# A change to a kernel

A Trainium2 kernel in Tile. Each change is traced through the code before it is run; then its result is given, and at the end why.

## The inputs

From the reference program:

~~~python
kernel_name = 'mk_seq_postln_d1_jaxref_r4_0c7530'
_drawn_inputs = setup_inputs
def setup_inputs(seed: int=0):
    np.random.seed(seed)
    _w = jnp.asarray
    def _L0_attn_setup():
        import jax, jax.numpy as jnp
        import numpy as np
        B, T, D = (1, 1024, 256)
        H, KD, VD = (16, 64, 64)
        MIN_THETA, MAX_THETA = (1.0, 10000.0)
        def _sin_cos(t, d, dtype):
            half = d // 2
            p = jnp.arange(half, dtype=dtype) / (half - 1)
            thetas = MIN_THETA * (MAX_THETA / MIN_THETA) ** p
            pos = jnp.arange(t, dtype=dtype)[:, None] / thetas[None, :]
            return (jnp.sin(pos), jnp.cos(pos))
        def _rope(x, sin, cos):
            d = x.shape[-1] // 2
            x_hi, x_lo = (x[..., :d], x[..., d:])
            y_lo = x_lo * cos + x_hi * sin
            y_hi = x_hi * cos - x_lo * sin
            return jnp.concatenate([y_lo, y_hi], axis=-1)
        key = jax.random.key(seed)
        k0, k1, k2 = jax.random.split(key, 3)
        x = jax.random.normal(k0, (B, T, D), dtype=jnp.float32)
        W_in = jax.random.normal(k1, ((2 * KD + VD) * H, D), dtype=jnp.float32) * 0.02
        b_in = jnp.zeros(((2 * KD + VD) * H,), dtype=jnp.float32)
        W_out = jax.random.normal(k2, (D, H * VD), dtype=jnp.float32) * 0.02
        b_out = jnp.zeros((D,), dtype=jnp.float32)
        return {'x': x, 'W_in': W_in, 'b_in': b_in, 'W_out': W_out, 'b_out': b_out}
    _L0_attn_in = _L0_attn_setup()
    def _L0_ffn_setup():
        import jax, jax.numpy as jnp
        import numpy as np
        N_EXPERTS = 16
        TOP_K = int(N_EXPERTS * 0.2)
        EPS = 1e-12
        key = jax.random.key(seed)
        ks = jax.random.split(key, 6)
        B, T, D, H, E = (4, 256, 256, 512, N_EXPERTS)
        x = jax.random.normal(ks[0], (B, T, D), dtype=jnp.float32)
        gate = jax.random.normal(ks[1], (D, E), dtype=jnp.float32)
        W1 = jax.random.normal(ks[2], (E, D, H), dtype=jnp.float32) * (1.0 / np.sqrt(D))
        b1 = jax.random.normal(ks[3], (E, H), dtype=jnp.float32) * 0.02
        W2 = jax.random.normal(ks[4], (E, H, D), dtype=jnp.float32) * (1.0 / np.sqrt(H))
        b2 = jax.random.normal(ks[5], (E, D), dtype=jnp.float32) * 0.02
        return {'x': x, 'gate': gate, 'W1': W1, 'b1': b1, 'W2': W2, 'b2': b2}
    _L0_ffn_in = _L0_ffn_setup()
    _d = {'L0_attn_x': _L0_attn_in['x'], 'L0_attn_W_in': _L0_attn_in['W_in'], 'L0_attn_b_in': _L0_attn_in['b_in'], 'L0_attn_W_out': _L0_attn_in['W_out'], 'L0_attn_b_out': _L0_attn_in['b_out'], 'L0_ffn_gate': _L0_ffn_in['gate'], 'L0_ffn_W1': _L0_ffn_in['W1'], 'L0_ffn_b1': _L0_ffn_in['b1'], 'L0_ffn_W2': _L0_ffn_in['W2'], 'L0_ffn_b2': _L0_ffn_in['b2']}
    _x0 = _d['L0_attn_x']
    _d['L0_attn_x'] = jax.random.normal(jax.random.fold_in(jax.random.key(seed), 1), (4, 1024, 256), dtype=_x0.dtype)
    del _x0
    return _d
def setup_inputs(seed=0):
    import zlib
    import numpy as np
    out = dict(_drawn_inputs(seed))
    spreads = {'L0_attn_b_in': (0.0, 0.1), 'L0_attn_b_out': (0.0, 0.1)}
    factors = {'L0_ffn_b1': 5.124, 'L0_ffn_b2': 3.541}
    for name, (base, spread) in spreads.items():
        noise = np.random.default_rng([zlib.crc32(name.encode()), seed]).standard_normal(out[name].shape)
        drawn = base * np.exp(spread * noise) if base else spread * noise
        out[name] = jnp.asarray(drawn.astype(out[name].dtype))
    for name, factor in factors.items():
        out[name] = (out[name] * factor).astype(out[name].dtype)
    return out
~~~

## The kernel

This version passes the check below. Parts that the changes do not touch are left out, as marked.

~~~python
from contextlib import ExitStack, nullcontext
import numpy as np
import concourse.bass as bass
import concourse.tile as tile
from concourse import mybir
from concourse._compat import with_exitstack
from concourse.bass import ds, ts
from concourse.masks import make_causal_mask, make_identity
FP = mybir.dt.float32
I32 = mybir.dt.int32
AF = mybir.ActivationFunctionType
ALU = mybir.AluOpType
AX = mybir.AxisListType
PSUM = bass.MemoryType.PSUM
SYNC = mybir.DependencyInfo(mybir.DependencyClass.Sync, mybir.DependencyReason.DATA)
NO_SYNC = mybir.DependencyInfo(mybir.DependencyClass.NoSync, mybir.DependencyReason.DATA)
P = 128
B, T, D = 4, 1024, 256
H, KD = 16, 64
NP = H // 2
HF = H * KD
DC = D // P
TC = T // P
NG = T // 512
NT = B * T
E, TOPK, FF = 16, 3, 512
FC = FF // P
NTC = NT // P
NTB = NT // 512
LN_EPS = 1e-5
GATE_EPS = 1e-12
BIG = 1e30
S_BITS = 8
S = 1 << S_BITS
SH = S // P
REG = NT // S
NBLK = E * (REG + 1) + 1
DX = D + 8
ID, GT, RK = D, D + 2, D + 5
# ... lines 40 to 42 left out
NHALF = (TOPK * NT + E * (P - 1)) // P - TOPK * NT // P
NHUSUAL = E // 2
NUSUAL = NL1 + NL2 + NHUSUAL
# ... lines 46 to 48 left out
WROW = B2_AT + D
SCALE = -0.125
DVE, ACT, PE = "dve", "act", "pe"
ALONE = ("bn_stats", "bn_aggr", "tensor_reduce", "reciprocal")
class Later:
    def __init__(self, engine, kind, todo, keep=lambda i: i):
        self.engine, self.kind, self.todo, self.keep = engine, kind, todo, keep
    def __getattr__(self, name):
        op = getattr(self.engine, name)
        def later(*args, **kw):
            n = max(int(np.prod(a.shape[1:])) for a in args if hasattr(a, "shape"))
            if self.kind == ACT:
                us = 0.15 + n / 1200
            elif name.startswith("bn"):
                us = 0.07 + n / 960
            else:
                us = 0.18 + n / (360 if name == "tensor_tensor_scan" else 960)
            self.todo.append(
                (self.kind, us, name in ALONE, lambda: self.keep(op(*args, **kw)))
            )
        return later
def layernorm(dve, act, pool, acc, n, eps_t):
    stats = pool.tile([P, n, 6], FP, tag="ln_stats", name="ln_stats", bufs=1)
    mv = pool.tile([P, n, 2], FP, tag="ln_mv", name="ln_mv", bufs=1)
    rstd = pool.tile([P, n], FP, tag="ln_rstd", name="ln_rstd", bufs=1)
    off = pool.tile([P, n], FP, tag="ln_off", name="ln_off", bufs=1)
# ... lines 75 to 86 left out
def attention(
    tc, ap_, ident, eps_t, zero, router, sums, v_d,
    x, xT, w_qk, w_v, b_qk, b_v, w_outT, b_out, cos_t, sin_t,
):
    nc = tc.nc
    with ExitStack() as ctx:
        def pool(name, bufs, **kw):
            return ctx.enter_context(tc.tile_pool(name=name, bufs=bufs, **kw))
# ... lines 95 to 112 left out
        def load_x(b, g):
            xts[b, g] = xp.tile([P, DC, 512], FP, tag="xT", name="xT")
            return nc.sync.dma_start(out=xts[b, g], in_=xT_v[b, :, :, ts(g, 512)])
        def load_acc(b):
            accs[b] = ap_.tile([P, TC, DX], FP, tag="acc", name="acc")
            late(nc.sync.dma_start(out=accs[b][:, :, :D], in_=x_v[b]))
        wqk, wv, wo = {}, {}, {}
        def load_qk(n):
            wqk[n] = wp.tile([P, DC, 2, P], FP, tag="wqk", name="wqk")
            return nc.sync.dma_start(out=wqk[n], in_=w_qk[n % NP])
        def load_v(n):
            wv[n] = wp.tile([P, DC, 2 * P], FP, tag="wv", name="wv")
            return nc.sync.dma_start(out=wv[n], in_=w_v[n % NP // 2])
        def load_o(n):
            wo[n] = wop.tile([P, D], FP, tag="wo", name="wo")
            return nc.sync.dma_start(out=wo[n], in_=w_outT[ts(n % NP, P)])
# ... lines 129 to 131 left out
        bqk = cp.tile([P, 2, NP], FP, tag="bqk")
        bv = cp.tile([P, NP], FP, tag="bv")
        cos = rp.tile([P, T], FP, tag="cos")
        sin = rp.tile([P, T], FP, tag="sin")
# ... lines 136 to 140 left out
        mask = cp.tile([P, 512], FP, tag="mask")
        nc.gpsimd.memset(mask[:, : 512 - P], 0.0)
        make_causal_mask(nc, mask[:, 512 - P :], BIG / SCALE)
        bo = cp.tile([P, D], FP, tag="bo")
        def load_rest():
            late(nc.sync.dma_start(out=bv, in_=b_v))
            late(nc.sync.dma_start(out=bo, in_=b_out.partition_broadcast(P)))
            load_acc(0)
        def load_router(dve):
            router.start(late, dve)
            for d in sums:
                late(nc.sync.dma_start(
                    out=d[NT:].rearrange("(p h) d -> p (h d)", p=P), in_=zero
                ))
        def residual(b, h):
            a = accs[b][:, ts(h, TC // 2), :D]
            after(nc.gpsimd.tensor_tensor(
                a, a, bo.unsqueeze(1).to_broadcast([P, TC // 2, D]), ALU.add,
            ), "divide")
        def store_x(b):
            nc.sync.dma_start(
                out=sums[0][ds(b * T, T)].rearrange("(c p) d -> p c d", p=P),
                in_=accs[b][:, :, :D],
            )
            late(nc.sync.dma_start(
                out=sums[1][ds(b * T, T)].rearrange("(p c) d -> p (c d)", p=P)
                .rearrange("p (k n) -> p k n", n=512),
                in_=zero.unsqueeze(1).to_broadcast([P, T * D // (P * 512), 512]),
            ))
        def normalise(b, small):
            layernorm(nc.vector, nc.scalar, small, accs[b], TC, eps_t)
            store_x(b)
        todo, spare, first, scatters = [], [], [], []
        def fill(kind, us, alone=False, port=0.0):
            t = 0.0
            while True:
                q = todo if todo and todo[0][0] == kind else spare if kind == DVE else []
                if not q:
                    break
                _, cost, single, go = q[0]
                start = t if single else max(t, port)
                if start + cost / 2 >= us or (alone and not single):
                    break
                t = start + cost
                q.pop(0)
                go()
        def behind_exp(i):
            return after(i, "exp")
        def scatter(k):
            for _ in range(min(k, len(scatters))):
                scatters.pop(0)()
        def batch_done(b):
            dve = Later(nc.vector, DVE, todo)
            layernorm(dve, Later(nc.scalar, ACT, todo, behind_exp), sp, accs[b], TC, eps_t)
            todo.append((ACT, 0.0, False, lambda: store_x(b)))
            rows = router.batch(b, accs[b], ps_s, "s", ps_s, "s", todo, behind_exp)
            todo.append((DVE, 0.0, True, lambda: scatters.extend(rows)))
            if b == B - 3:
                todo.append((DVE, 0.0, True, lambda: first.extend(
                    router.sure_list(Later(nc.vector, DVE, spare), 0, NL0)
                )))
        rot = {}
        raws, swps = {}, {}
        def project(n, i, g, kind=None):
            b, p = divmod(n, NP)
            if i == 0:
                half = rot[n, 0, g] = qkp.tile([P, 512], FP, tag=f"rotq{g}", name="rotq")
                part = raw = qkp.tile([P, 512], FP, tag="rawq", name="rawq")
                whole = True
            else:
                whole = (n, 1) in rot
                if not whole:
                    rot[n, 1] = qkp.tile([P, T], FP, tag="rotk", name="rotk")
                    raws[n] = qkp.tile([P, T], FP, tag="rawk", name="rawk", bufs=1)
                half, raw = rot[n, 1][:, ts(g, 512)], raws[n]
                part = raw[:, ts(g, 512)]
            ps = ps_s.tile([P, 512], FP, tag="s", name="pp")
# ... lines 218 to 230 left out
            if whole:
                if i == 0:
                    swp = swps[n, 0, g] = qkp.tile([P, 512], FP, tag="swq", name="swq")
                else:
                    swp = swps[n, 1] = qkp.tile([P, T], FP, tag="swk", name="swk", bufs=1)
                for r in range(4):
                    nc.sync.dma_start(out=swp[ts(r, 32), :], in_=raw[ts(r ^ 1, 32), :])
        def rotate(n, i, g=None):
            key = (n, i) if i else (n, i, g)
            swp, res = swps.pop(key), rot[key]
            eng = nc.vector if n == 0 and i else nc.gpsimd
            first = eng.tensor_tensor(
                swp, swp, cos if i else cos[:, ts(g, 512)], ALU.mult
            )
            if "divide" in order:
                after(first, "divide")
            eng.tensor_tensor(res, res, swp, ALU.add)
        def values(n, cc):
            b = n // NP
            v = vp.tile([P, 2, 2, P], FP, tag="v", name="v")
            ps = ps_s.tile([P, 2, 2 * P], FP, tag="s", name="vv")
# ... lines 252 to 259 left out
            if n // 2 not in vds:
                vds[n // 2] = v_d.tile([NG, 2, 32, 2, 4, 2 * P], FP, tag="v_d", name="v_d")
# ... lines 262 to 267 left out
        def spread(n, g, c=None):
            vr = vrp.tile([P, 16 if c is None else 8, P], FP, tag=f"v{g}{c}", name="vr")
            vrs[n, g, c] = vr
            v = vds[n // 2][g, n % 2]
            if c is not None:
                v = v[:, c : c + 1]
            for a in range(4):
                late(nc.sync.dma_start(out=vr[ts(a, 32)], in_=v.rearrange("q c k d -> q (c k d)")))
        probs = {}
        def scores(n, qcs, kind=None):
            k = rot[n, 1]
            parts = []
            for hh in range(2):
                pr = pp.tile([P, T], FP, tag="p", name="p")
# ... lines 282 to 285 left out
            for qc in qcs:
                w = (qc + 1) * P
                for k0 in range(0, w, 512):
                    n_k = min(512, w - k0)
                    for hh in range(2):
                        if qcs == (1, 0) and qc == 0:
                            s = parts[hh][4][:, 2 * P :]
                        else:
                            s = ps_s.tile([P, 512], FP, tag="s", name="s")
                        parts.append((qc, hh, k0, n_k, s))
                        nc.tensor.matmul(
                            s[:, :n_k], lhsT=rot[n, 0, qc // 4][ts(hh, KD), ts(qc % 4, P)],
# ... lines 298 to 300 left out
            for qc, hh, k0, n_k, s in parts:
                last = k0 + n_k == (qc + 1) * P
                m = sp.tile([P, 1], FP, tag=f"nmax{hh}", name="nmax")
# ... lines 304 to 313 left out
                if last:
                    pr = probs[n, qc, hh]
                    if hh == 0:
                        rsum = sp.tile([P, 2], FP, tag="rsum", name="rsum")
                        ends.append((qc, rsum))
                    order["exp"] = nc.scalar.activation(
                        pr, pr, AF.Exp, bias=m, scale=-1.0, accum_out=rsum[:, hh : hh + 1]
                    )
            return ends
        order = {}
        def after(i, kind):
            tc.add_manual_dep(i.ins, order[kind].ins.name, NO_SYNC, reason="issue order")
            return i
        def divide(n, ends, kind):
            for qc, rsum in ends:
                rinv = sp.tile([P, 2], FP, tag="rinv", name="rinv")
                order["inverse"] = after(nc.vector.reciprocal(rinv, rsum), kind)
                for hh in range(2):
                    pr = probs[n, qc, hh]
                    order["divide"] = router.behind = nc.gpsimd.tensor_scalar(
                        pr, pr, rinv[:, hh : hh + 1], 1.0, ALU.mult, ALU.mult
                    )
        turned = {}
        def turn(n, i, hh, h, kind):
            if n not in turned:
                turned[n] = (
                    tp.tile([P, 2, 4, 29, 32], FP, tag="first", name="t_first"),
                    tp.tile([P, 2, 4, 13, 32], FP, tag="last", name="t_last"),
                )
            n_j = min(4, i + 1 - 4 * h)
            order["turn"] = router.on_dve = after(nc.vector.transpose(
                turned[n][h][:, hh, :, ds(i - 4 * h, n_j, step=7 - 4 * h), :],
                probs[n, i, hh][:, ds(512 * h, n_j * P)].rearrange("p (j u q) -> p u j q", u=4, q=32),
            ), kind)
        st = {}
        def product(n, j):
            if j == TC - 1:
                st[n] = [ps_y.tile([P, 512], FP, tag="y", name="y_ps") for _ in range(4)]
# ... lines 352 to 355 left out
            for u in range(4):
                for hh in range(2):
                    for a in range(4):
                        if j == TC - 1 and a < u:
                            continue
                        nc.tensor.matmul(
                            st[n][a][ts(hh, KD), ds(32 * j, 32 * (TC - j))],
                            lhsT=v[ts(a, 32), c * 8 + 2 * u + jh % 2, ts(hh, KD)],
                            rhs=t[ts(a, 32), hh, u, ds(at, TC - j), :],
                            start=(j == TC - 1 and u == 0), stop=(j == 0 and u == 3),
                            skip_group_check=True,
                        )
        def close(n):
            p = n % NP
            yT = yp.tile([P, TC, 4, 32], FP, tag="yT")
            for a, y in enumerate(st.pop(n)):
                nc.scalar.activation(
                    yT[:, :, a, :], y[:, : 2 * P].rearrange("p (i q) -> p i q", q=32),
                    AF.Identity, bias=bv[:, p : p + 1],
                )
            st[n] = yT.rearrange("p i a q -> p (i a q)")
        def out(n, h):
            ps = ps_s.tile([P, 2, D], FP, tag="s", name="oo")
            for v in range(2):
                nc.tensor.matmul(
                    ps[:, v, :], lhsT=st[n][:, ts(2 * h + v, P)], rhs=wo[n],
                    start=True, stop=True,
                )
            return accs[n // NP][:, ds(2 * h, 2), :D], ps
        chunks = [(7,), (6,), (5,), (4,), (3, 2), (1, 0)]
        n_slots = len(chunks)
        n_pairs = B * NP
        for i, g in ((1, 0), (1, 1), (0, 1), (0, 0)):
            project(0, i, g)
# ... lines 390 to 394 left out
        def one_of(n):
            return 0 <= n < n_pairs
        with tc.manual_schedule(engines={mybir.EngineType.PE, mybir.EngineType.DVE}):
            for n in range(n_pairs + 2):
# ... lines 399 to 401 left out
                for k in range(n_slots):
                    here, before, ahead = (one_of(n + i) for i in (0, -1, 1))
                    part, ends, last = None, [], "scores"
                    if before:
                        scatter(1 if k == 0 else 2 if k == 2 and here else 0)
                        if k == 0:
                            fill(ACT, 4.0)
                    if k == 2:
                        fill(DVE, 2.2, port=0.9)
                        fill(ACT, 4.0)
                    if k == 1:
                        fill(DVE, 0.7, True)
                    if here:
                        ends = scores(n, chunks[k])
                    m, kk = divmod(n * n_slots + k - 2, n_slots)
                    rows = [(qc, h) for h in (1, 0) for qc in chunks[kk] if qc >= 4 * h]
                    def turns(last):
                        qc, h = rows.pop(0)
                        for hh in range(2 if one_of(m) else 0):
                            turn(m, qc, hh, h, last)
                            last = "turn"
                        return last
                    if k == 2:
                        last = turns(last)
                    if k == 5:
                        fill(DVE, 0.6, True)
                    if k in (2, 5) and ahead:
                        project(n + 1, 0, int(k == 2), last)
                        last = "part"
                    if k == 2 and before:
                        product(n - 1, 0)
                        close(n - 1)
                    if k == 4 and here:
                        product(n, 7)
                        product(n, 6)
                    if k in (0, 3, 4, 5) and one_of(n - 1 - (k == 0)):
                        part = out(n - 1 - (k == 0), (k - 3) % 4 if k else 3)
                    if k in (3, 5):
                        fill(PE, 0.5 if k == 3 else 2.7)
                    if k == 5 and here:
                        product(n, 5)
                    if k != 2:
                        last = turns(last)
                    if k == 0 and ahead:
                        project(n + 1, 1, 0, last)
                        last = "part"
                    if part:
                        a, ps = part
                        order["sum"] = after(nc.vector.tensor_tensor(a, ps, a, ALU.add), last)
                        last = "sum"
                    if k == 2:
                        fill(DVE, 0.8)
                    while rows:
                        last = turns(last)
                    if k == 1 and ahead:
                        project(n + 1, 1, 1, last)
                        fill(PE, 1.0)
                        last = "part"
                    if k == 5 and here:
                        scatter(1)
                    if n == n_pairs and k > 3:
                        fill(DVE, 9.0)
                    divide(n, ends, last)
                    if k in (3, 4) and n == n_pairs - 1:
                        scatter(2)
                    if k == 0 and one_of(n + 2) and n % 2 == 0:
                        late(load_v(n + 2))
                    if k == 0 and one_of(n):
                        spread(n, 1, 1)
                    if k == 1 and one_of(n):
                        late(load_o(n))
                        spread(n, 1, 0)
                        if one_of(n + 2):
                            late(load_qk(n + 2))
                    if k == 4 and one_of(n):
                        spread(n, 0)
                    if ahead:
                        if k == 2:
                            rotate(n + 1, 1)
                        elif k == 3:
                            rotate(n + 1, 0, 1)
                    if k == 0 and one_of(n):
                        rotate(n, 0, 0)
                    if k < 2 and before:
                        product(n - 1, 4 - 2 * k)
                        product(n - 1, 3 - 2 * k)
                    m = n + 2 - n % 2
                    if k in (3, 4) and one_of(m):
                        values(m, 2 * (n % 2) + k - 3)
                    if k in (1, 2) and n == 0:
                        values(0, k - 1)
                    if k in (0, 4):
                        if n < 2 and k == 4 * (1 - n):
                            residual(0, n)
                    if p == 0 and 0 < b < B and k in (0, 2):
                        residual(b, k // 2)
                    if k == 0 and p == 1 and 0 < b < B:
                        batch_done(b - 1)
                if b + 1 < B:
                    if p == NP - 1:
                        load_acc(b + 1)
                    if p == 4:
                        late(load_x(b + 1, 0))
                    if p == 6:
                        late(load_x(b + 1, 1))
            while todo:
                fill(todo[0][0], BIG)
            assert not spare
        return first, accs[B - 1], scatters, lambda small: normalise(B - 1, small)
class Router:
    def __init__(self, tc, ctx, ident, given, xs):
        self.tc, self.nc = tc, tc.nc
        self.ident, self.given, self.xs = ident, given, xs
        self.done = None
        self.kp = ctx.enter_context(tc.tile_pool(name="r_keep", bufs=1))
        self.rp = ctx.enter_context(tc.tile_pool(name="r_tmp", bufs=1))
    def start(self, late, dve):
        nc = self.nc
        def const(name, shape, pool=self.kp):
            a = self.given[name]
            t = pool.tile(shape, FP, tag=name, name=name)
            late(nc.sync.dma_start(out=t, in_=a.partition_broadcast(P) if len(a.shape) == 1 else a))
            return t
        c = self.consts = {
            "rank": const("rank", [P, E]),
            "base": const("base", [P, E]),
            "tile": const("tile", [P, NL2]),
            "tok": const("tok", [P, NTC]),
            "tri": const("tri", [P, P]),
        }
        self.gate_sb = self.kp.tile([P, DC, E], FP, tag="gate", name="gate_sb")
        late(nc.sync.dma_start(
            out=self.gate_sb, in_=self.given["gate"].rearrange("(c p) e -> p c e", p=P)
        ))
        c["ones"] = self.kp.tile([P, P], FP, tag="ones", name="ones")
        dve.memset(c["ones"], 1.0)
        c["base_blk"] = self.kp.tile([P, E], FP, tag="base_blk", name="base_blk")
        dve.tensor_scalar_mul(c["base_blk"], c["base"], 1.0 / S)
        self.at = self.kp.tile([P, E], FP, tag="at", name="at")
        dve.tensor_copy(self.at, c["base"])
        self.zeros = self.kp.tile([P, E * TC], FP, tag="zeros", name="zeros")
        dve.memset(self.zeros, 0.0)
        late(nc.sync.dma_start(out=self.xs[(NBLK - 1) * S :], in_=self.given["pad"]))
    def batch(self, b, acc, ps_t, t_tag, ps_p, p_tag, todo, keep=lambda i: i):
        nc, rp, kp, tc = self.nc, self.rp, self.kp, self.tc
        full = [P, TC, E]
        lg = rp.tile(full, FP, tag="lg", name="lg")
        st = {}
        def last(i):
            st["last"] = i
            return i
        dve, act = Later(nc.vector, DVE, todo, last), Later(nc.scalar, ACT, todo, keep)
        def bc(t):
            return t.unsqueeze(2).to_broadcast(full)
        def turn(tb):
            t = rp.tile([P, DC, 512], FP, tag="x2T", name="x2T")
            for c in range(DC):
                ps = ps_t.tile([P, 512], FP, tag=t_tag, name="x2_ps")
                for u in range(4):
                    nc.tensor.transpose(ps[:, ts(u, P)], acc[:, tb * 4 + u, ts(c, P)], self.ident)
                keep(nc.scalar.copy(t[:, c, :], ps))
            st["x2T"] = t
        def logits(tb):
            ps = ps_p.tile([P, 4, E], FP, tag=p_tag, name="lg_ps")
            for u in range(4):
                for c in range(DC):
                    nc.tensor.matmul(
                        ps[:, u, :], lhsT=st["x2T"][:, c, ts(u, P)], rhs=self.gate_sb[:, c, :],
                        start=(c == 0), stop=(c == DC - 1),
                    )
            keep(nc.scalar.copy(lg[:, ts(tb, 4), :], ps))
        tot = rp.tile([P, E, TC], FP, tag="tot", name="tot")
        slot = rp.tile(full, FP, tag="slot", name="slot")
        picks = rp.tile(full, FP, tag="picks", name="picks")
        def count():
            ps = ps_p.tile([P, 2, TC, E], FP, tag=p_tag, name="cnt_ps")
            for i, k in enumerate(("tri", "ones")):
                nc.tensor.matmul(
                    ps[:, i, :, :], lhsT=self.consts[k], rhs=picks, start=True, stop=True
                )
            keep(nc.scalar.copy(tot, ps[:, 1, :, :].rearrange("p c e -> p e c")))
            keep(nc.scalar.copy(slot, ps[:, 0, :, :]))
        def pe(us, go):
            todo.append((PE, us, False, go))
        pe(0.9, lambda: turn(0))
        pe(1.8, lambda: logits(0))
        pe(0.9, lambda: turn(1))
        pe(1.8, lambda: logits(1))
        top = rp.tile([P, TOPK, TC], FP, tag="top", name="top")
        dve.tensor_reduce(top[:, 0, :], lg, AX.X, ALU.max)
        dve.tensor_tensor(lg, lg, bc(top[:, 0, :]), ALU.subtract)
        pr = rp.tile(full, FP, tag="pr", name="pr")
        act.activation(pr, lg, AF.Exp)
        gr = rp.tile([P, TOPK, TC], FP, tag="gr", name="gr")
        s = rp.tile([P, TC], FP, tag="s", name="s")
        hots = rp.tile([P, TOPK, TC, E], FP, tag="hots", name="hots")
# ... lines 598 to 603 left out
                dve.tensor_reduce(top[:, r, :], lg, AX.X, ALU.max)
                dve.tensor_tensor(hot, lg, bc(top[:, r, :]), ALU.is_equal)
                dve.tensor_tensor(hot, hot, rank_b, ALU.mult)
            dve.tensor_reduce(best, hot, AX.X, ALU.max)
            dve.tensor_tensor(hot, rank_b, bc(best), ALU.is_equal)
            if r < TOPK - 1:
                dve.scalar_tensor_tensor(lg, hot, -3e38, lg, ALU.mult, ALU.add)
            if r == 0:
                dve.memset(gr[:, 0, :], 1.0)
                dve.tensor_reduce(s, pr, AX.X, ALU.add)
                dve.reciprocal(s, s)
            else:
                dve.tensor_tensor(picks, hots[:, 0] if r == 1 else picks, hot, ALU.add)
        act.activation(gr[:, 1:, :], top[:, 1:, :], AF.Exp)
        pe(0.5, count)
        by = s.unsqueeze(1).to_broadcast([P, TOPK, TC])
        dve.tensor_tensor(gr, gr, by, ALU.mult)
        dve.tensor_tensor(s, gr[:, 0, :], gr[:, 1, :], ALU.add)
        dve.tensor_tensor(s, s, gr[:, 2, :], ALU.add)
        dve.tensor_scalar_max(s, s, GATE_EPS)
        dve.reciprocal(s, s)
        dve.tensor_tensor(
            acc[:, :, GT : GT + TOPK].rearrange("p c r -> p r c"), gr, by, ALU.mult
        )
        def number():
            before = st["last"]
            last(nc.vector.tensor_copy(
                acc[:, :, ID:GT],
                self.consts["tok"][:, ts(b, TC)].unsqueeze(2).to_broadcast([P, TC, GT - ID]),
            ))
            tc.add_manual_dep(st["last"].ins, before.ins.name, NO_SYNC, reason="issue order")
        todo.append((DVE, 0.2, True, number))
        flat = pr.rearrange("p c e -> p (c e)")
        upto = flat.rearrange("p (e c) -> p e c", e=E)
        dve.tensor_tensor_scan(
            flat, tot.rearrange("p e c -> p (e c)"), self.zeros,
            0.0, ALU.add, ALU.add,
        )
        dve.tensor_tensor(tot, upto, tot, ALU.subtract)
        shift = rp.tile([P, E], FP, tag="shift", name="shift")
        dve.tensor_tensor(shift, self.at, tot[:, :, 0], ALU.subtract)
        dve.tensor_tensor(tot, tot, shift.unsqueeze(2).to_broadcast([P, E, TC]), ALU.add)
        dve.tensor_tensor(self.at, upto[:, :, TC - 1], shift, ALU.add)
        dve.tensor_tensor(slot, slot, tot.rearrange("p e c -> p c e"), ALU.add)
        slots = rp.tile([P, TOPK, TC], I32, tag="slots", name="slots")
        mine = rp.tile([P, TOPK, TC, E], FP, tag="mine", name="mine")
        dve.tensor_tensor(
            mine, hots, slot.unsqueeze(1).to_broadcast([P, TOPK, TC, E]), ALU.mult
        )
        dve.tensor_reduce(top, mine, AX.X, ALU.add)
        dve.tensor_copy(slots, top)
        st["slots"] = slots
        def scatter(c, r):
            i = nc.gpsimd.indirect_dma_start(
                out=self.xs,
                out_offset=bass.IndirectOffsetOnAxis(ap=st["slots"][:, r, c : c + 1], axis=0),
                in_=acc[:, c, :], in_offset=None,
            )
            self.apart(i, f"scatter{b}", "two tokens of an expert have two rows")
            tc.add_manual_dep(
                i.ins, self.behind.ins.name, NO_SYNC, reason="issue order"
            )
            return i
        return [lambda c=c, r=r: scatter(c, r) for c in range(TC) for r in range(TOPK)]
    def apart(self, i, group, reason):
        self.tc.declare_no_dep(i.ins, group=group, reason=reason)
        self.tc.add_to_no_dep_group(group, i.ins)
    def count(self, dve):
        cnt = self.rp.tile([P, E], FP, tag="cnt", name="cnt")
        dve.tensor_tensor(cnt, self.at, self.consts["base"], ALU.subtract)
        return cnt
    def blocks(self, dve, cnt, tag, bits=S_BITS):
        i = self.rp.tile([P, E], I32, tag="int", name="int")
        dve.tensor_copy(i, cnt)
        dve.tensor_scalar(
            i, i, bits, bits, ALU.logical_shift_right, ALU.logical_shift_left
        )
        out = self.kp.tile([P, E], FP, tag=tag, name=tag)
        dve.tensor_copy(out, i)
        dve.tensor_scalar_mul(out, out, 1.0 / (1 << bits))
        return out
    def upto(self, dve, n, tag):
        g = n.shape[1]
        incl = self.kp.tile([P, g], FP, tag=tag + "i", name=tag + "i")
        dve.tensor_tensor_scan(incl, n, self.zeros[:, :g], 0.0, ALU.add, ALU.add)
        excl = self.kp.tile([P, g], FP, tag=tag + "e", name=tag + "e")
        dve.tensor_tensor(excl, incl, n, ALU.subtract)
        return incl, excl
    def tiles(self, dve, k, n_tiles, start, incl, excl, q):
        rp, kp = self.rp, self.kp
        g, n_blk = start.shape[1], NBLK * S // q
        full = [P, n_tiles, g]
        step = rp.tile([P, 2 * E], FP, tag="step", name="step")[:, :g]
        dve.tensor_tensor(step, start, excl, ALU.subtract)
        rise = rp.tile([P, 2 * E], FP, tag="rise", name="rise")[:, :g]
        dve.tensor_tensor(rise[:, : g - 1], step[:, 1:], step[:, : g - 1], ALU.subtract)
        dve.tensor_scalar(
            rise[:, g - 1 :], step[:, g - 1 :], -1.0, 4.0 * n_blk, ALU.mult, ALU.add
        )
        tile_n = self.consts["tile"][:, :n_tiles]
        le = rp.tile([P, NL2, 2 * E], FP, tag="le", name="le")[:, :n_tiles, :g]
        dve.tensor_tensor(
            le, incl.unsqueeze(1).to_broadcast(full), tile_n.unsqueeze(2).to_broadcast(full),
            ALU.is_le,
        )
        et = rp.tile([P, NL2], FP, tag="et", name="et")[:, :n_tiles]
        dve.tensor_reduce(et, le, AX.X, ALU.add)
        dve.tensor_scalar_min(et, et, float(g - 1))
        if g > E:
            over = rp.tile([P, NL2], FP, tag="over", name="over")[:, :n_tiles]
            dve.tensor_scalar(over, et, float(E), -float(E), ALU.is_ge, ALU.mult)
            dve.tensor_tensor(et, et, over, ALU.add)
        expert = kp.tile([P, n_tiles], I32, tag=f"expert{k}", name=f"expert{k}")
        dve.tensor_copy(expert, et)
        rank = kp.tile([P, n_tiles], FP, tag=f"rank{k}", name=f"rank{k}")
        dve.tensor_scalar(rank, et, -1.0, float(E), ALU.mult, ALU.add)
        dve.tensor_tensor(le, le, rise.unsqueeze(1).to_broadcast(full), ALU.mult)
        blk = rp.tile([P, NL2], FP, tag="blk", name="blk")[:, :n_tiles]
        dve.tensor_reduce(blk, le, AX.X, ALU.add)
        dve.scalar_tensor_tensor(blk, blk, step[:, 0:1], tile_n, ALU.add, ALU.add)
        dve.tensor_scalar_min(blk, blk, float(n_blk - 1))
        block = kp.tile([P, n_tiles], I32, tag=f"block{k}", name=f"block{k}")
        dve.tensor_copy(block, blk)
        return expert, block, rank
    def ends(self, dve):
        i = self.kp.tile([P, E], I32, tag="ends", name="ends")
        dve.tensor_copy(i, self.at)
        def pad(e):
            v = self.nc.sync.value_load(i[0:1, e : e + 1], min_val=0, max_val=(NBLK - 2) * S)
            d = self.nc.sync.dma_start(out=self.xs[ds(v, S)], in_=self.given["pad"])
            self.apart(d, f"scatter{B - 1}", "the rows behind an expert's last")
        return [lambda e=e: pad(e) for e in range(E)]
    def taken(self, dve, excl, n, limit, tag):
        out = self.kp.tile([P, n.shape[1]], FP, tag=tag, name=tag)
        dve.tensor_scalar(out, excl, -1.0, float(limit), ALU.mult, ALU.add)
        dve.tensor_scalar_max(out, out, 0.0)
        dve.tensor_tensor(out, out, n, ALU.min)
        return out
    def sure_list(self, dve, k, limit):
        n = self.blocks(dve, self.count(dve), f"full{k}")
        start = self.consts["base_blk"]
        if self.done is not None:
            dve.tensor_tensor(n, n, self.done, ALU.subtract)
            start = self.kp.tile([P, E], FP, tag="from", name="from")
# ... lines 748 to 755 left out
    def second_lists(self, dve):
# ... lines 757 to 759 left out
        n = kp.tile([P, 2 * E], FP, tag="items", name="items")
        start = kp.tile([P, 2 * E], FP, tag="start", name="start")
        whole, odd = n[:, :E], n[:, E:]
# ... lines 763 to 774 left out
        dve.tensor_scalar_mul(whole, whole, float(SH))
        incl, excl = self.upto(dve, n, "s")
        self.used = kp.tile([P, 1], I32, tag="used", name="used")
        dve.tensor_copy(self.used, incl[:, 2 * E - 1 :])
        return wide, self.tiles(dve, 3, NHALF, start, incl, excl, P)
def moe(tc, router, first, late_rows, last_norm, acc, ident, eps_t, wall, xs, sums, out):
    nc = tc.nc
    with ExitStack() as ctx:
        def pool(name, bufs, **kw):
            return ctx.enter_context(
                tc.tile_pool(name=name, bufs=bufs, reuse_waits="tile", **kw)
            )
        xp = pool("m_x", 7)
        gp = pool("m_g", 8)
        wp = pool("m_w", 5)
        xgp = pool("m_xg", 2)
        hp = pool("m_h", 2)
        yp = pool("m_y", 8)
        op = pool("m_out", NTC // 4)
        sp = pool("m_small", 3)
        ps_t = pool("ps_t", 2, space=PSUM)
        ps_h = pool("ps_h", 3, space=PSUM)
        ps_o = pool("ps_o", 2, space=PSUM)
        ps_r = pool("ps_r", 1, space=PSUM)
        wall_v = wall.rearrange("(e p) r -> e p r", p=P)
        st = {}
        lists = [first, None, None, None]
        order = [(0, i) for i in range(NL0)] + [(1, i) for i in range(NL1 - NL0)]
        n_first = NL2 - 3 * NHUSUAL
        order += [(2, i) for i in range(n_first)]
        for i in range(NHUSUAL):
            order += [(2, n_first + 3 * i + u) for u in range(3)] + [(3, i)]
        order += [(3, i) for i in range(NHUSUAL, NHALF)]
        def of(t):
            k, i = order[t]
            return lists[k], i
        def halves(t):
            return 1 if order[t][0] == 3 else SH
        def sums_of(t):
            return sums[1 if NUSUAL - 6 <= t < NUSUAL else t % 2]
        def behind(i):
            tc.add_manual_dep(i.ins, router.behind.ins.name, NO_SYNC, reason="issue order")
            router.behind = i
            return i
        rows_v = {
            1: xs.rearrange("(k p) d -> k p d", p=P),
            SH: xs.rearrange("(k p h) d -> k p (h d)", p=P, h=SH),
        }
        def load(t):
            (expert, block, _), i = of(t)
            nh = halves(t)
            x = xp.tile([P, SH, DX], FP, tag="x", name="x")
            k = nc.sync.value_load(
                block[0:1, i : i + 1], min_val=0, max_val=NBLK * SH // nh - 1
            )
            d = nc.sync.dma_start(
                out=x[:, :nh].rearrange("p h d -> p (h d)"),
                in_=rows_v[nh][ds(k, 1)].rearrange("o p r -> (o p) r"),
            )
            if t < NL0:
                router.apart(d, f"scatter{B - 2}", "whole blocks of the earlier batches")
            if t < NL1:
                router.apart(d, f"scatter{B - 1}", "whole blocks of the earlier batches")
            w = wp.tile([P, WROW], FP, tag="w", name="w")
            e = nc.sync.value_load(expert[0:1, i : i + 1], min_val=0, max_val=E - 1)
            nc.sync.dma_start(out=w, in_=wall_v[ds(e, 1)].rearrange("o p r -> (o p) r"))
            st[t] = [x, w]
        def turn(t):
            (_, _, rank), i = of(t)
            x, nh = st[t][0], halves(t)
            ps = ps_t.tile([P, DC, S], FP, tag="t")
            for c in range(DC):
                for h in range(nh):
                    nc.tensor.transpose(ps[:, c, ts(h, P)], x[:, h, ts(c, P)], ident)
            xg = xgp.tile([P, DC, S], FP, tag="xg")
            with in_turn(t < NUSUAL):
                small(t, xg, ps)
        def in_turn(usual=True):
            return tc.issue_after(router.on_dve.ins) if usual else nullcontext()
        def small(t, xg, ps):
            (_, _, rank), i = of(t)
            x, nh = st[t][0], halves(t)
            st["turned"] = nc.vector.tensor_copy(xg[:, :, : nh * P], ps[:, :, : nh * P])
            ids = gp.tile([P, SH], I32, tag="ids", name="ids")
            nc.vector.tensor_copy(ids[:, :nh], x[:, :nh, ID])
            mine = gp.tile([P, SH, TOPK], FP, tag="mine", name="mine")
            nc.vector.tensor_scalar(
                mine[:, :nh], x[:, :nh, RK : RK + TOPK], rank[:, i : i + 1], 1.0,
                ALU.is_equal, ALU.mult,
            )
            nc.vector.tensor_tensor(
                mine[:, :nh], mine[:, :nh], x[:, :nh, GT : GT + TOPK], ALU.mult
            )
            gates = gp.tile([P, SH], FP, tag="gates", name="gates")
            nc.vector.tensor_reduce(gates[:, :nh], mine[:, :nh], AX.X, ALU.add)
            st[t] += [xg, ids, gates]
        def hidden(t):
            _, w, xg, _, _ = st[t]
            n = halves(t) * P
            hid = hp.tile([P, FC, S], FP, tag="hid")
            per = 512 // n
            for f0 in range(0, FC, per):
                ps = ps_h.tile([P, per, n], FP, tag="h")
                for f in range(f0, f0 + per):
                    for c in range(DC):
                        nc.tensor.matmul(
                            ps[:, f - f0, :], lhsT=w[:, ds(c * FF + f * P, P)], rhs=xg[:, c, :n],
                            start=(c == 0), stop=(c == DC - 1),
                        )
                for f in range(f0, f0 + per):
                    nc.scalar.activation(
                        hid[:, f, :n], ps[:, f - f0, :], AF.Relu, bias=w[:, ds(B1_AT + f, 1)]
                    )
            st[t].append(hid)
        def expert_out(t):
            _, w, _, ids, gates, hid = st.pop(t)
            nh = halves(t)
            ps = ps_o.tile([P, SH, D], FP, tag="o")
            for h in range(nh):
# ... lines 894 to 898 left out
            y = yp.tile([P, SH, D], FP, tag="y")
# ... lines 900 to 904 left out
            for h in range(nh):
                router.on_dve = nc.vector.tensor_scalar(
                    y[:, h, :], y[:, h, :], gates[:, h : h + 1], 1.0, ALU.mult, ALU.mult
                )
            for h in range(nh):
# ... lines 910 to 913 left out
                if before is not None:
                    tc.declare_no_dep(
                        s.ins, before.ins, reason="an expert has a token once: other rows"
                    )
                before = s
                if late_rows:
                    rows_of_last_but_one(3)
                elif spread_rows and t >= 5:
                    spread_rows.pop(0)()
        todo = []
        spread_rows = router.batch(B - 1, acc, ps_t, "t", ps_r, "r", todo)
        def steps(k):
            while todo and (todo[0][0] != PE or k > 0):
                kind, _, _, go = todo.pop(0)
                k -= kind == PE
                go()
        side = {1: [lambda: steps(1)], 2: [lambda: steps(2)], 3: [lambda: steps(1)], 5: [lambda: steps(1)]}
        def row():
            spread_rows.pop(0)()
        def rows_of_last_but_one(k, wait=False):
            for _ in range(min(k, len(late_rows))):
                i = late_rows.pop(0)()
                if wait:
                    tc.add_manual_dep(
                        i.ins, st["turned"].ins.name, SYNC, reason="apart from the rows before"
                    )
        def more_sure():
            with in_turn():
                lists[1] = router.sure_list(nc.vector, 1, NL1 - NL0)
        def second():
            lists[2:] = router.second_lists(nc.vector)
        for t in range(6, 14):
            side[t] = [row]
        side[9].append(second)
        side[0] = [lambda: rows_of_last_but_one(2, True)]
        side[4] = [lambda: rows_of_last_but_one(len(late_rows))]
        side[2].append(more_sure)
        ends = []
        for t in range(8, 16):
            side.setdefault(t, []).append(
                lambda: [ends.pop(0)() for _ in range(2)] if ends or ends.extend(router.ends(nc.vector)) is None else 0
            )
        sums_v = [s[:NT].rearrange("(p c) d -> p c d", p=P) for s in sums]
        out_v = out.rearrange("b t d -> (b t) d").rearrange("(p c) d -> p c d", p=P)
        n_k = NTC // 4
        res = [op.tile([P, 4, D], FP, tag="r", name="res") for _ in range(n_k)]
        def first_sums():
            for k, r in enumerate(res):
                nc.sync.dma_start(out=r, in_=sums_v[0][:, ts(k, 4), :])
        side[NUSUAL - 4] = [first_sums]
        def run(t0, t1, begun=lambda: None):
# ... lines 965 to 983 left out
        run(0, NUSUAL, lambda: last_norm(sp))
        used = nc.values_load(router.used[0:1, 0:1], min_val=0, max_val=NHALF)
        with tc.If(used > NHUSUAL):
            run(NUSUAL, len(order))
            first_sums()
        def statistics(k):
            more = op.tile([P, 4, D], FP, tag="more", name="more")
# ... lines 991 to 993 left out
            stats = sp.tile([P, 4, 6], FP, tag="o_stats", name="o_stats")
            mv = sp.tile([P, 4, 2], FP, tag="o_mv", name="o_mv")
# ... lines 996 to 999 left out
            rstd = sp.tile([P, 4], FP, tag="o_rstd", name="o_rstd")
            nc.scalar.activation(rstd, mv[:, :, 1], AF.Sqrt, bias=eps_t)
            rstds.append(rstd)
            mvs.append(mv)
        def scale(k):
            r, rstd, mv = res[k], rstds[k], mvs[k]
            nc.vector.reciprocal(rstd, rstd)
            off = sp.tile([P, 4], FP, tag="o_off", name="o_off")
            nc.vector.scalar_tensor_tensor(off, mv[:, :, 0], -1.0, rstd, ALU.mult, ALU.mult)
            for i in range(4):
                nc.scalar.activation(
                    r[:, i, :], r[:, i, :], AF.Identity,
                    bias=off[:, i : i + 1], scale=rstd[:, i : i + 1],
                )
            nc.sync.dma_start(out=out_v[:, ts(k, 4), :], in_=r)
        with tc.manual_schedule(engines={mybir.EngineType.DVE, mybir.EngineType.Activation}):
# ... lines 1016 to 1024 left out
):
    nc = tc.nc
    cp = ctx.enter_context(tc.tile_pool(name="const", bufs=1))
    ap_ = ctx.enter_context(tc.tile_pool(name="acc", bufs=3))
    ident = cp.tile([P, P], FP, tag="ident")
    make_identity(nc, ident)
    eps_t = cp.tile([P, 1], FP, tag="eps")
    nc.vector.memset(eps_t, LN_EPS)
    zero = cp.tile([P, 512], FP, tag="zero")
    nc.gpsimd.memset(zero, 0.0)
    dp = ctx.enter_context(tc.tile_pool(name="dram", bufs=1, space=bass.MemoryType.DRAM))
    sums = [dp.tile([NT + S, D], FP, tag=f"sums{i}", name=f"sums{i}") for i in range(2)]
    xs = dp.tile([NBLK * S, DX], FP, tag="xs", name="xs")
    v_d = ctx.enter_context(tc.tile_pool(name="v_dram", bufs=2, space=bass.MemoryType.DRAM))
# ... lines 1039 to 1041 left out
    }
    router = Router(tc, ctx, ident, given, xs)
    first, acc, late_rows, last_norm = attention(
        tc, ap_, ident, eps_t, zero, router, sums, v_d,
        x, xT, w_qk, w_v, b_qk, b_v, w_outT, b_out, cos_t, sin_t,
    )
    moe(tc, router, first, late_rows, last_norm, acc, ident, eps_t, wall, xs, sums, out)
def rope_tables():
    half = KD // 2
    p = np.arange(half, dtype=np.float32) / np.float32(half - 1)
    thetas = np.float32(1.0) * np.float32(10000.0) ** p
    pos = np.arange(T, dtype=np.float32)[:, None] / thetas[None, :]
    sin, cos = np.sin(pos).T, np.cos(pos).T
    return (
        np.ascontiguousarray(np.concatenate([cos] * 4), dtype=np.float32),
        np.ascontiguousarray(np.concatenate([sin, -sin] * 2), dtype=np.float32),
    )
def expert_rows(w1, b1, w2, b2):
    rows = [
        w1.reshape(E, DC, P, FF).transpose(0, 2, 1, 3).reshape(E, P, DC * FF),
        w2.reshape(E, FC, P, D).transpose(0, 2, 1, 3).reshape(E, P, FC * D),
        b1.reshape(E, FC, P).transpose(0, 2, 1),
        np.broadcast_to(b2[:, None, :], (E, P, D)),
    ]
    return np.concatenate(rows, axis=2).reshape(E * P, WROW)
def kernel(**inputs):
    import concourse.bacc as bacc
# ... lines 1069 to 1098 left out
    for name, a in given.items():
        a = np.ascontiguousarray(a)
        arrays[f"in_{name}_dram"] = a
        args.append(
            nc.dram_tensor(f"in_{name}_dram", a.shape, mybir.dt.from_np(a.dtype), kind="ExternalInput").ap()
        )
    args.append(nc.dram_tensor("out_0_dram", (B, T, D), FP, kind="ExternalOutput").ap())
# ... lines 1106 to 1110 left out
~~~

## The check

Each version is built for the chip and then run in the instruction-level simulator with its race detector on. The run must end, and the outputs must be finite and agree with the reference within bounds. A version can fail by a data race, a semaphore race, a deadlock, NaN or inf, wrong values, a read of memory that it has not written, or a refusal by the build. The simulator fills memory that was never written with NaN and refuses most reads of bytes that still belong to an earlier tile. Tile gives a tile its slot at its first write; tiles of one tag take their slots in the order in which the code first writes them, while other ready work may be reordered; a deadlock over slots is found when the kernel is built.

## Change 1, to the kernel above

~~~diff
--- before.py
+++ after.py
@@ -461,6 +461,8 @@
                         scatter(1)
                     if n == n_pairs and k > 3:
                         fill(DVE, 9.0)
+                    if n > n_pairs and k == 0:
+                        scatter(4)
                     divide(n, ends, last)
                     if k in (3, 4) and n == n_pairs - 1:
                         scatter(2)
@@ -513,6 +515,7 @@
         self.tc, self.nc = tc, tc.nc
         self.ident, self.given, self.xs = ident, given, xs
         self.done = None
+        self.scattered = [[] for _ in range(B)]
         self.kp = ctx.enter_context(tc.tile_pool(name="r_keep", bufs=1))
         self.rp = ctx.enter_context(tc.tile_pool(name="r_tmp", bufs=1))
     def start(self, late, dve):
@@ -660,6 +663,7 @@
                 in_=acc[:, c, :], in_offset=None,
             )
             self.apart(i, f"scatter{b}", "two tokens of an expert have two rows")
+            self.scattered[b].append(i)
             tc.add_manual_dep(
                 i.ins, self.behind.ins.name, NO_SYNC, reason="issue order"
             )
@@ -831,6 +835,9 @@
                 out=x[:, :nh].rearrange("p h d -> p (h d)"),
                 in_=rows_v[nh][ds(k, 1)].rearrange("o p r -> (o p) r"),
             )
+            if t == 0:
+                for row in router.scattered[B - 3]:
+                    tc.add_manual_dep(d.ins, row.ins.name, SYNC, reason="rows of earlier batches")
             if t < NL0:
                 router.apart(d, f"scatter{B - 2}", "whole blocks of the earlier batches")
             if t < NL1:
~~~

### Trace

1. The hunks, in order.
 - `attention`: at `n > n_pairs and k == 0`, `scatter(4)` pops up to four closures. Each is an indirect DMA from `acc[:, c, :]` to `xs`, with indices in `slots`.
 - `Router.__init__`: four Python lists, `self.scattered`.
 - `Router.batch.scatter`: appends the instruction to `self.scattered[b]`.
 - `load`: at `t == 0`, SYNC edges to the x load from every row of `scattered[B - 3]`, which is batch 1.
 No tile, tag, PSUM bank or shape changes.

2. When does the new line run? `n_pairs = 4 * 8 = 32` and the loop is `range(34)`, so `n > 32` means only n = 33, k = 0. There `before = one_of(32)` is false, so the existing `scatter(1 if k == 0 ...)` does not run in that slot, and `here` is false. The line emits at most four rows, once.

3. Which rows are left? `batch_done(b - 1)` runs at p = 1 for b = 1, 2, 3, so at n = 9, 17, 25. Each gives `TC * TOPK = 24` rows once its todo reaches `scatters.extend(rows)`. The pops per n are 1 (k = 0), 2 (k = 2) and 1 (k = 5), so a batch takes about six n out of eight; n = 31 adds 2 + 2, and n = 32 adds one at k = 0. The remainder at n = 33 belongs to batch 2. `min(k, len(scatters))` covers an empty list.

4. Are the operands of those rows alive and written? The closure reads `st["slots"]` and `acc` of batch 2. The closures enter `scatters` only in a todo item behind `dve.tensor_copy(slots, top)`, so the write of `slots` precedes in program order and Tile tracks it. Pool `acc` has bufs=3: batch 3 took the slot of batch 0, not of batch 2. `slots` in `r_tmp` has bufs=1, and its next writer is batch B - 1 in `moe`, emitted behind the PE step of `side[5]`. That is later than these reads, so the release covers them.

5. Does the row's NO_SYNC edge name an existing instruction? `self.behind` is the last `nc.gpsimd.tensor_scalar` of `divide`, from n = 31, as `ends` is empty for n = 32 and 33. It is on the same Pool queue and earlier. Both operands of the indirect DMA are in SBUF and DRAM, on the engine that the Trainium skill's DMA page gives for indirect transfers.

6. Could the four rows hit bytes that a first-list load reads? Loads with `t < NL0` are declared apart from `scatter{B - 2}`. `first` is built at `b == B - 3`, from counts after batches 0 and 1, floored to whole blocks. Batch 2 takes slots from `self.at` onward, which is behind those blocks in each expert. Disjoint bytes close it. The body of `sure_list` is partly left out. Loads of `NL0 <= t < NL1` are not apart from batch 2, so the tracked order still holds for them.

7. Is `scattered[1]` full when `load(0)` is traced? Batch 1's rows are queued after n = 17, and drained before batch 2's are appended. Even any leftover would be first in the list, and 4 per n drains 24 in about six n. `load` is in `moe`, after `attention` returns. So the edges point at earlier instructions, and the direction matches `after`, where the first argument depends on the named one.

8. Can the new wait be met by the wrong increments? Several rows of batch 2 may be in flight when the load waits for rows of batch 1. The rows of batches 1 and 2 are in different no-dep groups and write the same `xs`, so Tile orders batch 2's rows behind batch 1's by semaphore. When batch 2's increments begin, batch 1's have all arrived, so its count cannot be supplied by them.

9. Could a cycle form? The load on SP waits on Pool DMAs whose own inputs come from batch 1's DVE work; none of them needs anything in `moe`. The new rows wait only on attention work. No cycle.

10. What does `moe` do with fewer `late_rows`? `rows_of_last_but_one` takes a `min`. `side[4]` emptied the list already, and `spread_rows` needs `t >= 5`, so spread rows start no earlier than that even with `late_rows` empty. The remaining rows of `side[0]` keep `wait=True`; `st["turned"]` is untouched. `run` is left out and is not guessed at.

11. Forecast: nothing found fails. The riskiest access is the write of `xs` by the four earlier rows beside the loads of `first`; whole blocks counted before batch 2 close it, and `load(0)` now waits explicitly for batch 1. The version is expected to pass.

Verdict before the run: it passes the check (chance of passing: 77 in 100).

### Result

The version passed the check. It also gave the right result on a Trainium2 chip.

## Why change 1 passed

A near version failed with a data race:

~~~text
RaceCondition: Single-core race (core 0)
READ(xs_74) without proper synchronization with prior op WRITE(xs_74) that updates DMASW2_49 to 80, but this READ only waited on DMASW2_49 >= 64. Both are SDMA packets (numbered per (queue, engine) ring, over the whole run, in the order their producers registered them): prior is packet #34 on SWDGE queue 0 (qPoolDynamic) engine 4; current is packets on HWDGE queue of SP (qSPDynamicHW) engines 0,1,2,3,4,5,6,7,8,9,10,11,12,13,14,15 (#1013 on engine 0): different DMA queues, and nothing but a waited semaphore orders packets across queues. Remedy: wait the earlier DMA's semaphore before issuing th [cut]
[cut]
~~~

From that version to this one:

~~~diff
--- before.py
+++ after.py
@@ -516,4 +516,5 @@
         self.ident, self.given, self.xs = ident, given, xs
         self.done = None
+        self.scattered = [[] for _ in range(B)]
         self.kp = ctx.enter_context(tc.tile_pool(name="r_keep", bufs=1))
         self.rp = ctx.enter_context(tc.tile_pool(name="r_tmp", bufs=1))
@@ -663,4 +664,5 @@
             )
             self.apart(i, f"scatter{b}", "two tokens of an expert have two rows")
+            self.scattered[b].append(i)
             tc.add_manual_dep(
                 i.ins, self.behind.ins.name, NO_SYNC, reason="issue order"
@@ -834,4 +836,7 @@
                 in_=rows_v[nh][ds(k, 1)].rearrange("o p r -> (o p) r"),
             )
+            if t == 0:
+                for row in router.scattered[B - 3]:
+                    tc.add_manual_dep(d.ins, row.ins.name, SYNC, reason="rows of earlier batches")
             if t < NL0:
                 router.apart(d, f"scatter{B - 2}", "whole blocks of the earlier batches")
~~~

The place most easily broken is the first expert load in `moe`. It reads whole blocks of `xs` that batches 0 and 1 filled, while `router.apart` exempts it from `scatter{B - 2}` and `scatter{B - 1}`. Batch 1's rows must have landed.

The near version lacked `self.scattered` and the edges at `t == 0`. Its message shows an SP read of `xs_74` that waited for `DMASW2_49 >= 64`, where the prior Pool-queue write brings that semaphore to 80: one DMA of 16 short. The write is not tied to a row by name. It is likely a row of batch 1, since adding SYNC edges from `router.scattered[B - 3]` alone made the version pass. Why the builder's own tracking stopped at 64 is not printed.

As to batch 1's rows, the edges suffice for the later loads too: they are issued from SP after the first, and the DMA page says a semaphore wait is made on the issuing sequencer before dispatch. Batch 2's earlier scatters go to slots behind the whole blocks counted for `first`.

The deciding rule is in the message and the DMA page alike: across queues a waited completion semaphore, at its full count, orders a DMA read behind a DMA write.

The chip run gave the right result; no chip run of the near version is shown.

The trace in hindsight. The forecast was right. Step 7 comes nearest to the deciding fact: the list for batch 1 holds all 24 rows before `load(0)` is traced (4 pops per n, 6 values of n), so the SYNC edges cover each row. The trace did not see that these edges are needed; step 11 treats them as an addition to the block argument, and no step asks why loads after `t == 0` need none. Step 8 rests on a guess about how the builder orders two no-dep groups; steps 6 and 10 touch the left-out parts of `sure_list` and `run`. The pass in the simulator's race detector settles the doubts on ordering in steps 6 and 8, and the build and the end of the run settle step 9, for that run only.

To carry over. When indirect scatters are moved ahead of loads exempted from some scatter groups, check that each such load is still ordered behind the full completion of every scatter whose rows it reads, for example by its own wait or by being issued on the same sequencer behind a load that waits for it.
